# Token-shift product of the FFN mixing stage moved from the vector engine to the scalar engine, with the waits of the mixing pipeline rearranged

A Trainium2 kernel in raw Bass, reviewed for correctness before it was run.

## The reference

~~~python
import numpy as np
import jax
import jax.numpy as jnp
def _softmax(x, axis=-1):
    return jax.nn.softmax(x, axis=axis)
def _gelu(x):
    return jax.nn.gelu(x, approximate=True)
def _silu(x):
    return jax.nn.silu(x)
def _sigmoid(x):
    return jax.nn.sigmoid(x)
def _layernorm(x, axis=-1, eps=1e-05):
    m = jnp.mean(x, axis=axis, keepdims=True)
    v = jnp.var(x, axis=axis, keepdims=True)
    return (x - m) / jnp.sqrt(v + eps)
def _scatter_add(tgt, idx, src, axis=0):
    return tgt.at[idx].add(src)
def _segment_sum(src, seg, n):
    return jax.ops.segment_sum(src, seg, n)
kernel_name = 'mk_xattn_ffn_d1_seqx_r2_5da952'
def setup_inputs(seed: int=0):
    np.random.seed(seed)
    _w = jnp.asarray
    def _rec_inputs():
        import jax
        import jax.numpy as jnp
        _rk = jax.random.key(seed)
        x = -0.0003929 + 0.9999 * jax.random.normal(jax.random.fold_in(_rk, 1), (16, 512, 512), jnp.float32)
        _lenS = 512 - jax.random.randint(jax.random.fold_in(_rk, 7), (16,), 0, max(1, 512 // 4) + 1, jnp.int32)
        _lenS2 = 512 - jax.random.randint(jax.random.fold_in(_rk, 8), (16,), 0, max(1, 512 // 4) + 1, jnp.int32)
        _ctx_2048P = jax.random.normal(jax.random.fold_in(_rk, 11), (16, 16, 1024), jnp.float32)
        _ctx_2048c = jax.random.dirichlet(jax.random.fold_in(_rk, 511), 0.3 * jnp.ones((16,), jnp.float32), (16, 512))
        _ctx_2048t = jnp.einsum('bsk,bkd->bsd', _ctx_2048c, _ctx_2048P)
        _ctx_2048t = _ctx_2048t * jax.lax.rsqrt(jnp.mean(jnp.square(_ctx_2048t)) + 1e-12) * 0.953939
        ctx_2048 = 4.13588e-05 + 0.999923 * (_ctx_2048t + 0.3 * jax.random.normal(jax.random.fold_in(_rk, 611), (16, 512, 1024), jnp.float32))
        _validS = jnp.arange(512)[None, :] < _lenS[:, None]
        _validS2 = jnp.arange(512)[None, :] < _lenS2[:, None]
        _causal = jnp.tril(jnp.ones((512, 512), dtype=bool))
        mask_BxS2_if0 = jnp.where(jnp.ones((16, 512), dtype=bool), 4, 0).astype(jnp.int32)
        return (x, ctx_2048, mask_BxS2_if0)
    x, ctx_2048, mask_BxS2_if0 = _rec_inputs()
    def _L0_xattn_setup():
        import jax, jax.numpy as jnp
        import numpy as np
        B, L, P = (4, 2048, 512)
        D_MODEL = 512
        D_GLOBAL = 1024
        HEADDIM = 32
        EPSILON = 0.001
        RMS_EPS = 1e-05
        def rmsnorm(x, g, eps=RMS_EPS):
            var = jnp.mean(jnp.square(x), axis=-1, keepdims=True)
            return x * jax.lax.rsqrt(var + eps) * g
        def _hnet_depool(h, h_patch_full, patch_lens):
            h_patch = h_patch_full[..., :D_MODEL]
            bsz, plen = (h_patch.shape[0], h_patch.shape[1])
            seqlen = h.shape[1]
            logp = jnp.full((bsz, plen), -EPSILON, dtype=jnp.float32)
            bidx = jnp.cumsum(patch_lens, axis=1) - 1
            boundary_mask = jnp.zeros((bsz, seqlen), dtype=jnp.int32)
            boundary_mask = boundary_mask.at[jnp.arange(bsz)[:, None], bidx].set(1)
            dt = (-jnp.log(-jnp.expm1(logp))).astype(h_patch.dtype)
            x = h_patch / dt[..., None]
            n_heads = D_MODEL // HEADDIM
            A = -jnp.ones((n_heads,), dtype=jnp.float32)
            bcoef = jnp.exp(logp).astype(h_patch.dtype)
            x4 = x.reshape(bsz, plen, n_heads, HEADDIM)
            a = jnp.exp(dt[:, :, None] * A[None, None, :])
            u = (dt * bcoef)[:, :, None, None] * x4
            a_b = jnp.broadcast_to(a[..., None], u.shape)
            def comb(lft, rgt):
                aL, uL = lft
                aR, uR = rgt
                return (aL * aR, uL * aR + uR)
            _, s = jax.lax.associative_scan(comb, (a_b, u), axis=1)
            depool = s.reshape(bsz, plen, D_MODEL)
            plug = jnp.clip(jnp.cumsum(boundary_mask, axis=1) - 1, 0, plen - 1)
            depool_out = depool[jnp.arange(bsz)[:, None], plug]
            return depool_out + h
        key = jax.random.key(seed)
        k1, k2, k3, k4 = jax.random.split(key, 4)
        embeds = jax.random.normal(k1, (B, L, D_MODEL), dtype=jnp.float32)
        patch_embeds = jax.random.normal(k2, (B, P, D_GLOBAL), dtype=jnp.float32)
        patch_lens = jnp.full((B, P), L // P, dtype=jnp.int64)
        W_in = jax.random.normal(k3, (D_MODEL, D_MODEL), dtype=jnp.float32) * 0.02
        b_in = jnp.zeros((D_MODEL,), dtype=jnp.float32)
        g_res = jnp.ones((D_MODEL,), dtype=jnp.float32)
        g_init = jnp.ones((D_GLOBAL,), dtype=jnp.float32)
        return {'embeds': embeds, 'patch_embeds': patch_embeds, 'patch_lens': patch_lens, 'W_in': W_in, 'b_in': b_in, 'g_res': g_res, 'g_init': g_init}
    _L0_xattn_all = _L0_xattn_setup()
    _L0_xattn_in = {k: v for k, v in _L0_xattn_all.items() if k in ('W_in', 'b_in', 'g_res', 'g_init')}
    del _L0_xattn_all
    def _L0_ffn_setup():
        import jax, jax.numpy as jnp
        import numpy as np
        DIM = 512
        def _reference_tuple_inner(x, W_r, W_k, W_v, mu_r, mu_k):
            B, T, C = x.shape
            x_prev = jnp.concatenate([jnp.zeros((B, 1, C), x.dtype), x[:, :-1, :]], axis=1)
            xr = mu_r * x + (1.0 - mu_r) * x_prev
            xk = mu_k * x + (1.0 - mu_k) * x_prev
            r = jax.nn.sigmoid(jnp.einsum('btc,dc->btd', xr, W_r))
            k = jnp.einsum('btc,dc->btd', xk, W_k)
            k_act = jnp.square(jax.nn.relu(k))
            out = r * jnp.einsum('btc,dc->btd', k_act, W_v)
            new_state = x[:, -1, :]
            return (out, new_state)
        key = jax.random.key(seed)
        ks = jax.random.split(key, 6)
        B, T, C = (8, 1024, DIM)
        x = jax.random.normal(ks[0], (B, T, C), dtype=jnp.float32)
        s = 1.0 / np.sqrt(C)
        W_r = jax.random.uniform(ks[1], (C, C), jnp.float32, -s, s)
        W_k = jax.random.uniform(ks[2], (C, C), jnp.float32, -s, s)
        W_v = jax.random.uniform(ks[3], (C, C), jnp.float32, -s, s)
        mu_r = jax.random.uniform(ks[4], (C,), jnp.float32)
        mu_k = jax.random.uniform(ks[5], (C,), jnp.float32)
        return {'x': x, 'W_r': W_r, 'W_k': W_k, 'W_v': W_v, 'mu_r': mu_r, 'mu_k': mu_k}
    _L0_ffn_all = _L0_ffn_setup()
    _L0_ffn_in = {k: v for k, v in _L0_ffn_all.items() if k in ('W_r', 'W_k', 'W_v', 'mu_r', 'mu_k')}
    del _L0_ffn_all
    return {'x': x, 'ctx_2048': ctx_2048, 'mask_BxS2_if0': mask_BxS2_if0, 'L0_xattn_W_in': _L0_xattn_in['W_in'], 'L0_xattn_b_in': _L0_xattn_in['b_in'], 'L0_xattn_g_res': _L0_xattn_in['g_res'], 'L0_xattn_g_init': _L0_xattn_in['g_init'], 'L0_ffn_W_r': _L0_ffn_in['W_r'], 'L0_ffn_W_k': _L0_ffn_in['W_k'], 'L0_ffn_W_v': _L0_ffn_in['W_v'], 'L0_ffn_mu_r': _L0_ffn_in['mu_r'], 'L0_ffn_mu_k': _L0_ffn_in['mu_k']}
def reference(x, ctx_2048, mask_BxS2_if0, L0_xattn_W_in, L0_xattn_b_in, L0_xattn_g_res, L0_xattn_g_init, L0_ffn_W_r, L0_ffn_W_k, L0_ffn_W_v, L0_ffn_mu_r, L0_ffn_mu_k):
    import jax
    import jax.numpy as jnp
    def _L0_xattn_ref(embeds, patch_embeds, patch_lens, W_in, b_in, g_res, g_init):
        import jax, jax.numpy as jnp
        import numpy as np
        B, L, P = (4, 2048, 512)
        D_MODEL = 512
        D_GLOBAL = 1024
        HEADDIM = 32
        EPSILON = 0.001
        RMS_EPS = 1e-05
        def rmsnorm(x, g, eps=RMS_EPS):
            var = jnp.mean(jnp.square(x), axis=-1, keepdims=True)
            return x * jax.lax.rsqrt(var + eps) * g
        def _hnet_depool(h, h_patch_full, patch_lens):
            h_patch = h_patch_full[..., :D_MODEL]
            bsz, plen = (h_patch.shape[0], h_patch.shape[1])
            seqlen = h.shape[1]
            logp = jnp.full((bsz, plen), -EPSILON, dtype=jnp.float32)
            bidx = jnp.cumsum(patch_lens, axis=1) - 1
            boundary_mask = jnp.zeros((bsz, seqlen), dtype=jnp.int32)
            boundary_mask = boundary_mask.at[jnp.arange(bsz)[:, None], bidx].set(1)
            dt = (-jnp.log(-jnp.expm1(logp))).astype(h_patch.dtype)
            x = h_patch / dt[..., None]
            n_heads = D_MODEL // HEADDIM
            A = -jnp.ones((n_heads,), dtype=jnp.float32)
            bcoef = jnp.exp(logp).astype(h_patch.dtype)
            x4 = x.reshape(bsz, plen, n_heads, HEADDIM)
            a = jnp.exp(dt[:, :, None] * A[None, None, :])
            u = (dt * bcoef)[:, :, None, None] * x4
            a_b = jnp.broadcast_to(a[..., None], u.shape)
            def comb(lft, rgt):
                aL, uL = lft
                aR, uR = rgt
                return (aL * aR, uL * aR + uR)
            _, s = jax.lax.associative_scan(comb, (a_b, u), axis=1)
            depool = s.reshape(bsz, plen, D_MODEL)
            plug = jnp.clip(jnp.cumsum(boundary_mask, axis=1) - 1, 0, plen - 1)
            depool_out = depool[jnp.arange(bsz)[:, None], plug]
            return depool_out + h
        h = rmsnorm(embeds, g_res)
        h = jnp.einsum('bld,ed->ble', h, W_in) + b_in
        h_patch = rmsnorm(patch_embeds, g_init)
        return _hnet_depool(h, h_patch, patch_lens)
    def _L0_ffn_ref(x, W_r, W_k, W_v, mu_r, mu_k):
        import jax, jax.numpy as jnp
        import numpy as np
        DIM = 512
        def _reference_tuple_inner(x, W_r, W_k, W_v, mu_r, mu_k):
            B, T, C = x.shape
            x_prev = jnp.concatenate([jnp.zeros((B, 1, C), x.dtype), x[:, :-1, :]], axis=1)
            xr = mu_r * x + (1.0 - mu_r) * x_prev
            xk = mu_k * x + (1.0 - mu_k) * x_prev
            r = jax.nn.sigmoid(jnp.einsum('btc,dc->btd', xr, W_r))
            k = jnp.einsum('btc,dc->btd', xk, W_k)
            k_act = jnp.square(jax.nn.relu(k))
            out = r * jnp.einsum('btc,dc->btd', k_act, W_v)
            new_state = x[:, -1, :]
            return (out, new_state)
        return _reference_tuple_inner(x, W_r, W_k, W_v, mu_r, mu_k)[0]
    x = x + _L0_xattn_ref(_layernorm(x, axis=-1), ctx_2048, mask_BxS2_if0, L0_xattn_W_in, L0_xattn_b_in, L0_xattn_g_res, L0_xattn_g_init)
    x = x + _L0_ffn_ref(_layernorm(x, axis=-1), L0_ffn_W_r, L0_ffn_W_k, L0_ffn_W_v, L0_ffn_mu_r, L0_ffn_mu_k)
    return x
_drawn_inputs = setup_inputs
def setup_inputs(seed=0):
    import zlib
    import numpy as np
    out = dict(_drawn_inputs(seed))
    spreads = {'L0_xattn_b_in': (0.0, 0.1), 'L0_xattn_g_res': (1.0, 0.2), 'L0_xattn_g_init': (1.0, 0.2)}
    factors = {'L0_ffn_W_r': 3.705, 'L0_ffn_mu_r': 8.0}
    for name, (base, spread) in spreads.items():
        noise = np.random.default_rng([zlib.crc32(name.encode()), seed]).standard_normal(out[name].shape)
        drawn = base * np.exp(spread * noise) if base else spread * noise
        out[name] = jnp.asarray(drawn.astype(out[name].dtype))
    for name, factor in factors.items():
        out[name] = (out[name] * factor).astype(out[name].dtype)
    return out
~~~

## The kernel before

This version passed the check below.

Parts that the change does not touch are left out, as marked.

~~~python
import math
from contextlib import ExitStack
import numpy as np
import concourse.bass as bass
from concourse import mybir
F32 = mybir.dt.float32
F32R = mybir.dt.float32r
BF16 = mybir.dt.bfloat16
I32 = mybir.dt.int32
U32 = mybir.dt.uint32
ALU = mybir.AluOpType
ACT = mybir.ActivationFunctionType
P = 128
LN_EPS = 1e-5
RMS_EPS = 1e-5
EPSILON = 0.001
RING = 3
class Batch:
    def __init__(self, q, off):
        self.q, self.off = q + off // RING if isinstance(q, int) else q, off
        if isinstance(q, int):
            self.off = off % RING
# ... lines 23 to 30 left out
    def exists(self, count):
        return not self.fixed or 0 <= self.number() < count
def reached(eng, semaphore, batch, per_batch, done):
    value = batch.number() * per_batch + done
    if isinstance(value, int) and value <= 0:
        return
    eng.wait_ge(semaphore, value)
# ... lines 38 to 56 left out
def build(nc, x, x_turned, ctx, patch_lens, w_in, b_in, g_res, g_init, w_r, w_k, w_v, mu_r, mu_k, out):
    B, S, D = x.shape
    DG = ctx.shape[2]
    C = D // P
    T = S // P
    H16, W32 = 16, 32
    LAST = B - 1
    SCAN = 3
    assert D == 512 and S == 512 and DG == 2 * D and B == 16 and H16 * W32 == S
    powers = decay_powers()
    input_gain = math.exp(-EPSILON)
    with ExitStack() as stack:
        def sb(name, shape, dt=F32):
            return stack.enter_context(nc.sbuf_tensor(name, shape, dt))
        def sem(name):
            return stack.enter_context(nc.semaphore(name))
        def sems(names):
            return [sem(name) for name in names.split()]
        bank = [stack.enter_context(nc.psum_tensor(f"bank{i}", [P, 512], F32)) for i in range(8)]
        mask_rows = nc.dram_tensor("mask_rows", [B, S], F32, kind="Internal").ap()
        s_rows = nc.dram_tensor("s_rows", [S, D], F32, kind="Internal").ap()
        wt_hi = [sb(f"w{n}_hi", [P, C, D], F32R) for n in "irkv"]
        wt_lo = [sb(f"w{n}_lo", [P, C, D], F32R) for n in "irkv"]
        WIN, WR, WK, WV = range(4)
# ... lines 81 to 83 left out
        normed = sb("normed", [P, T, D])
        turned = sb("turned", [P, C, S + 1])
        xk_hi, xk_lo = sb("xk_hi", [P, C, S], F32R), sb("xk_lo", [P, C, S], F32R)
        xr_hi, xr_lo = sb("xr_hi", [P, C, S], F32R), sb("xr_lo", [P, C, S], F32R)
        gate = sb("gate", [P, T, D])
        scratch = sb("scratch", [P, 4, S])
        ctx_rows = sb("ctx_rows", [P, DG])
        u = sb("u", [P, D])
# ... lines 92 to 98 left out
        decay_hi, decay_lo = sb("decay_hi", [P, 2, P], F32R), sb("decay_lo", [P, 2, P], F32R)
        mus = sb("mus", [P, 4, C])
        g_cols = sb("g_cols", [P, C])
        count_i = sb("count_i", [P, W32], I32)
# ... lines 103 to 115 left out
        mask_b, ones_b, sums_b, plug_b = (far_scanned[0:B, :], normed[0:B, 1, :], normed[0:B, 2, :], normed[0:B, 3, :])
        low_hot = scratch[:, 0:2, :].rearrange("p a b -> p (a b)").bitcast(BF16).rearrange("p (n w) -> p n w", w=W32)
        high_hot = scratch[:, 2, :].bitcast(BF16).rearrange("p (n h) -> p n h", h=H16)
        def f32(ap):
            return ap.bitcast(F32)
        staged = [gate, turned[:, :, 1:S + 1], ring[2], gate]
        lens_loaded, bias_loaded, g_ctx_loaded, mus_loaded, g_loaded = sems("lens_loaded bias_loaded g_ctx_loaded mus_loaded g_loaded")
        w_loaded = [sem(f"w_loaded{i}") for i in range(4)]
        x_loaded = [sem(f"x_loaded{i}") for i in range(RING)]
        xt_loaded, ctx_loaded = sems("xt_loaded ctx_loaded")
        half_ready, ident_ready, average_ready, counts_ready, decay_ready, decay_hi_ready, decay_lo_ready = sems(
            "half_ready ident_ready average_ready counts_ready decay_ready decay_hi_ready decay_lo_ready")
        zero_ready, ones_ready, zeros_ready, s_zeroed, g_ready, mus_ready = sems("zero_ready ones_ready zeros_ready s_zeroed g_ready mus_ready")
        pad_ready, plug_step, index_turned, hots_ready, mask_counted, mask_copied, mask_stored, mask_loaded = sems(
            "pad_ready plug_step index_turned hots_ready mask_counted mask_copied mask_stored mask_loaded")
# ... lines 131 to 140 left out
        far_carried, far_s, far_copied, far_stored, far_over = sems("far_carried far_s far_copied far_stored far_over")
        bn_b_done, mv_b_done, v_b_done, rs_b_done, yn_ready, yn_turned, yt_ready = sems(
            "bn_b_done mv_b_done v_b_done rs_b_done yn_ready yn_turned yt_ready")
        carried, mixed, mix_hi_ready, mix_lo_ready = sems("carried mixed mix_hi_ready mix_lo_ready")
        r_done, gate_ready, k_done, relu_ready, square_ready, ka_hi_ready, ka_lo_ready = sems(
            "r_done gate_ready k_done relu_ready square_ready ka_hi_ready ka_lo_ready")
        v_done, gated, out_ready = sems("v_done gated out_ready")
        stored = [sem(f"stored{t}") for t in range(T)]
        dve_passed, pool_passed = sems("dve_passed pool_passed")
        def tile(t):
            return slice(t * P, (t + 1) * P)
        def is_first(b, n=0):
            return b.fixed and b.number() == n
        def is_last(b):
            return b.fixed and b.number() == LAST
        def ka(b):
            return (xt_hi, xt_lo) if is_last(b) else (xr_hi, xr_lo)
        def scan_bank(b):
            return bank[4 + SCAN if is_first(b, 1) else SCAN]
        def first_bank(b, t):
            return bank[4 + t if is_first(b) else t]
        def mix_row(b, i):
            return (1 - i // C if is_last(b) else i // C), i % C
        x_rows = x.rearrange("b (t p) d -> b p t d", p=P)
        xt_rows = x_turned.rearrange("b (c p) s -> b p c s", p=P)
# ... lines 166 to 170 left out
        SHIFTS = [1 << k for k in range(S.bit_length() - 1)]
        PAD = S // 2
        INDEX_STEP = len(SHIFTS) + 4
        PLUG_STEP = INDEX_STEP + 3 + 2
        block = stack.enter_context(nc.Block())
        @block.sync
        def _(sp):
# ... lines 178 to 206 left out
            def iteration(b):
                new = b.plus(2)
                if new.exists(B) and not is_first(new, 1):
                    reached(sp, xt_lo_ready, new.plus(-1), 2, 2)
                    load_xt(new)
                    reached(sp, out_ready, b.plus(-1), T, T)
                    if is_first(new, 2):
                        sp.wait_ge(w_lo_ready[WK], C)
                    load_x(new)
# ... lines 216 to 225 left out
        def _(pool):
# ... lines 227 to 236 left out
            def make_decay():
                nc.gpsimd.memset(decay[:, :, :], 0.0).then_inc(decay_ready, 1)
                steps = 1
                for k, value in enumerate(powers):
                    for which, base in ((0, 0), (1, P)):
                        pool.wait_ge(decay_ready, max(steps - 1, 1))
                        nc.gpsimd.affine_select(out=decay[:, which, :], in_=decay[:, which, :],
                                                compare_op=ALU.not_equal, fill=value, base=base - k,
                                                pattern=[[1, P]], channel_multiplier=-1).then_inc(decay_ready, 1)
# ... lines 246 to 268 left out
            def far(b):
                n = far_count(pool, b)
                with pool.If(n[0] > 0):
                    for c in range(1, T):
                        done = n[1] * (T - 1) + c
                        if c == 1:
                            reached(pool, u_ready, b, 1, 1)
                        else:
                            pool.wait_ge(far_u, done - 1)
                        hold(pool, pool_passed)
# ... lines 279 to 287 left out
            def add_patches(b):
                if not is_first(b):
                    reached(pool, dep_added, b.plus(-1), T * 16, T * 16)
                nc.gpsimd.tensor_copy(patch_now[:, :], patch_of[:, bass.ds(b.number(), 1), :].rearrange("p a t -> p (a t)")
# ... lines 292 to 296 left out
                for t in range(T):
                    pool.indirect_dma_start(ring[b.slot][:, t, :], None, s_rows[:, :],
                                            bass.IndirectOffsetOnAxis(ap=patch_now[:, t:t + 1], axis=0),
                                            compute_op=ALU.add).then_inc(dep_added, 16)
# ... lines 301 to 303 left out
            def iteration(b):
                nxt, new = b.plus(1), b.plus(2)
                if nxt.exists(B):
                    root_b(nxt)
                if is_first(b):
                    root_c(new)
                    root_a(new)
                elif new.exists(B) and not is_first(new, 1):
                    root_a(new)
                    root_c(new)
# ... lines 314 to 316 left out
                if new.exists(B):
                    far(new)
                    add_patches(new)
                if is_first(nxt):
                    root_a(new)
                    weight_lo(WK)
# ... lines 323 to 346 left out
        def _(pe):
# ... lines 348 to 351 left out
            def project_tile(b, t, c):
                last = product(first_bank(b, t)[:, :], xt_hi[:, c, tile(t)], xt_lo[:, c, tile(t)],
                               wt_hi[WIN][:, c, :], wt_lo[WIN][:, c, :], c == 0, c == C - 1)
                if c == C - 1:
                    last.then_inc(proj_done, 1)
                elif is_first(b) and c == C // 2 - 1 and t == T - 1:
                    last.then_inc(first_half_read, 1)
            def project(b):
                for t in range(T):
                    reached(pe, yt_ready, b.plus(-1), T, t + 1)
                    if t == 0:
                        reached(pe, xt_lo_ready, b, 2, 2)
# ... lines 364 to 369 left out
            def far(b):
                n = far_count(pe, b)
                with pe.If(n[0] > 0):
                    for c in range(1, T):
                        done = n[1] * (T - 1) + c
                        if c > 1:
                            pe.wait_ge(far_copied, done - 1)
                        else:
                            reached(pe, s_copied, b, 1, 1)
                        product(scan_bank(b)[:, :], decay_hi[:, 1, :], decay_lo[:, 1, :], u_hi[:, :], u_lo[:, :],
# ... lines 380 to 383 left out
            def gate_product(b):
                order = [(t, c) for t in range(T) for c in range(C)]
                if is_first(b):
                    order = [(t, c) for c in range(C) for t in range(T)]
                for t, c in order:
                    if c == 0:
                        reached(pe, gated, b.plus(-1), T, t + 1)
                    if t == 0:
                        reached(pe, mix_lo_ready, b, 2 * C, c + 1 + (C if is_last(b) else 0))
                        if is_first(b):
                            pe.wait_ge(w_lo_ready[WR], C)
                    last = product(bank[4 + t][:, :], xr_hi[:, c, tile(t)], xr_lo[:, c, tile(t)],
# ... lines 396 to 398 left out
            def key_product(b):
                for m in range(C):
                    if is_first(b):
                        pe.wait_ge(w_lo_ready[WK], C)
                    if is_last(b):
                        reached(pe, yt_ready, b, T, T)
                    else:
                        reached(pe, x2_ready, b.plus(1), T, m + 1)
                    for c in range(C):
                        if m == 0:
                            reached(pe, mix_lo_ready, b, 2 * C, c + 1 + (0 if is_last(b) else C))
                        last = product(bank[m][:, :], wt_hi[WK][:, c, tile(m)], wt_lo[WK][:, c, tile(m)],
                                       xk_hi[:, c, :], xk_lo[:, c, :], c == 0, c == C - 1)
                    last.then_inc(k_done, 1)
            def value_product(b, t, first, last):
                ka_hi, ka_lo = ka(b)
                if first == 0:
                    reached(pe, gate_ready, b, T, t + 1)
                    if is_first(b) and t == 0:
                        pe.wait_ge(w_lo_ready[WV], C)
                for m in range(first, last):
                    if t == 0:
                        reached(pe, ka_lo_ready, b, C, m + 1)
                    done = product(bank[4 + t][:, :], ka_hi[:, m, tile(t)], ka_lo[:, m, tile(t)],
                                   wt_hi[WV][:, m, :], wt_lo[WV][:, m, :], m == 0, m == C - 1)
                if last == C:
                    done.then_inc(v_done, 1)
            def turn(b):
                for t in range(T):
                    reached(pe, yn_ready, b, T, t + 1)
                    if b.plus(-1).exists(B):
                        reached(pe, relu_ready, b.plus(-1), C, t + 1)
                    if t == SCAN and b.plus(1).exists(B):
                        reached(pe, s_copied, b.plus(1), 1, 1)
                        reached(pe, far_over, b.plus(1), 1, 1)
# ... lines 434 to 437 left out
            def iteration(b):
                nxt, new = b.plus(1), b.plus(2)
                if is_first(nxt):
                    first_steps(new)
                    return
                if nxt.exists(B) and not is_first(nxt, 1):
                    project(nxt)
                if b.exists(B) and not is_last(b):
                    gate_product(b)
                    key_product(b)
# ... lines 448 to 458 left out
                if new.exists(B):
                    scan(new)
                    far(new)
                if b.exists(B) and not is_last(b):
                    for t in range(2, T):
                        value_product(b, t, 0, C)
                if nxt.exists(B) and not is_last(nxt):
                    turn(nxt)
            def first_steps(b):
# ... lines 468 to 497 left out
            last.then_inc(mask_counted, 1)
            pe.wait_ge(decay_lo_ready, 1)
            scan(Batch(0, 0))
            for c in range(C):
                reached(pe, xt_lo_ready, Batch(0, 0), 2, c // 2 + 1)
                pe.wait_ge(w_lo_ready[WIN], c + 1)
                for t in range(T):
                    project_tile(Batch(0, 0), t, c)
                    if c == 0 and t == 1:
                        pe.wait_ge(plug_step, PLUG_STEP)
                        for j in range(T):
                            nc.tensor.transpose(bank[0][:, j * B:(j + 1) * B], plug_b[:, tile(j)], ident[0:B, 0:B])
                        nc.tensor.matmul(bank[1][0:1, 0:B], plug_b[:, S - 1:S], ident[0:B, 0:B], start=True,
                                         stop=True).then_inc(plug_turned, 1)
                if c == 2:
                    pe.wait_ge(table_ready, 2)
                    far(Batch(0, 0))
            batches(pe, iteration, B)
        @block.scalar
        def _(act):
            def copy(to, of):
                return nc.scalar.activation(to, of, ACT.Copy)
            def weight_hi(w):
                for c in range(C):
                    if w == WIN:
                        act.wait_ge(w_centred, c + 1)
                    else:
                        act.wait_ge(w_loaded[w], 16)
                    copy(wt_hi[w][:, c, :], staged[w][:, c, :]).then_inc(w_hi_ready[w], 1)
            def x_hi(b, n):
                reached(act, xt_loaded, b, 16, 16)
                if is_first(b, 1) and n == 0:
                    act.wait_ge(first_half_read, 1)
                else:
                    reached(act, proj_done, b.plus(-1), T, T)
                copy(xt_hi[:, 2 * n:2 * n + 2, :], xt[:, 2 * n:2 * n + 2, :]).then_inc(xt_hi_ready, 1)
            def u_high(b):
                reached(act, u_ready, b, 1, 1)
                reached(act, far_over, b.plus(-1), 1, 1)
                reached(act, s_done, b.plus(-1), 1, 1)
                copy(u_hi[:, :], u[:, :]).then_inc(u_hi_ready, 1)
            def store_scan(b):
                reached(act, s_copied, b, 1, 1)
                reached(act, dep_added, b.plus(-1), T * 16, T * 16)
                act.dma_start(s_rows[0:P, :], scanned[:, :]).then_inc(s_stored, 16)
            def mix_hi(b, first, last):
                for i in range(first, last):
                    which, c = mix_row(b, i)
                    reached(act, mixed, b, 2 * C, i + 1)
                    if i == 0:
                        reached(act, k_done, b.plus(-1), C, C)
                    if which == 0 and c == 0:
                        reached(act, v_done, b.plus(-1), T, T)
                    copy((xr_hi, xk_hi)[which][:, c, :], scratch[:, 2 + i % 2, :]).then_inc(mix_hi_ready, 1)
            def gates(b):
                for t in range(T):
                    reached(act, r_done, b, T, t + 1)
                    reached(act, stored[t], b, 16, 0)
                    if is_first(b):
                        act.wait_ge(w_lo_ready[WV], C)
                    nc.scalar.activation(gate[:, t, :], bank[4 + t][:, :], ACT.Sigmoid).then_inc(gate_ready, 1)
            def squares(b):
                for m in range(C):
                    reached(act, k_done, b, C, m + 1)
                    if m == 0:
                        reached(act, mix_lo_ready, b, 2 * C, 2 * C)
                    if m >= 2:
                        reached(act, ka_lo_ready, b, C, m - 1)
                    nc.scalar.activation(scratch[:, m % 2, :], bank[m][:, :], ACT.Relu).then_inc(relu_ready, 1)
                    reached(act, relu_ready, b, C, m + 1)
                    nc.scalar.activation(scratch[:, 2 + m % 2, :], scratch[:, m % 2, :], ACT.Square).then_inc(square_ready, 1)
                    reached(act, square_ready, b, C, m + 1)
                    copy(ka(b)[0][:, m, :], scratch[:, 2 + m % 2, :]).then_inc(ka_hi_ready, 1)
            def turned_out(b):
                for t in range(T):
                    reached(act, yn_turned, b, T, t + 1)
                    if t == 0:
                        reached(act, mix_lo_ready, b.plus(-1), 2 * C, 2 * C)
                        if is_first(b):
                            act.wait_ge(w_lo_ready[WR], C)
                    copy(turned[:, :, 1 + t * P:1 + (t + 1) * P],
                         first_bank(b, t)[:, :].rearrange("p (c n) -> p c n", c=C)).then_inc(yt_ready, 1)
            def iteration(b):
                nxt, new = b.plus(1), b.plus(2)
                if b.exists(B):
                    if is_last(b):
                        mix_hi(b, C, 2 * C)
                        squares(b)
                        gates(b)
                    else:
                        mix_hi(b, 0, 2 * C)
                        gates(b)
                if is_first(b):
                    squares(b)
                    u_high(new)
                if new.exists(B) and not is_first(new, 1):
                    x_hi(new, 0)
                    x_hi(new, 1)
                if b.exists(B) and not is_last(b) and not is_first(b):
                    squares(b)
                if is_last(nxt):
                    turned_out(nxt)
                    mix_hi(nxt, 0, C)
                if is_first(nxt):
                    x_hi(new, 1)
                    u_high(new)
# ... lines 604 to 607 left out
                elif new.exists(B):
                    if not is_first(b):
                        u_high(new)
                    store_scan(new)
                if nxt.exists(B) and not is_last(nxt) and not is_first(nxt):
                    turned_out(nxt)
            act.dma_start(g_cols[:, :], g_res.rearrange("(c p) -> p c", p=P),
# ... lines 615 to 617 left out
            for n, mu in enumerate((mu_r, mu_k)):
                act.dma_start(mus[:, n, :], mu.rearrange("(c p) -> p c", p=P),
                              allow_slow_non_contiguous=True).then_inc(mus_loaded, 16)
            act.wait_ge(zeros_ready, 1)
            copy(turned[:, :, 0:1], scanned[:, 0:C].unsqueeze(2)).then_inc(zero_ready, 1)
            for n in range(1, T):
                act.dma_start(s_rows[tile(n), :], scanned[:, :]).then_inc(s_zeroed, 16)
            act.wait_ge(g_loaded, 16)
            act.wait_ge(w_loaded[WIN], 16)
            for c in range(C):
                nc.scalar.activation(staged[WIN][:, c, :], staged[WIN][:, c, :], ACT.Copy,
                                     scale=g_cols[:, c:c + 1]).then_inc(g_applied, 1)
            x_hi(Batch(0, 0), 0)
            x_hi(Batch(0, 0), 1)
            act.wait_ge(g_ctx_loaded, 16)
            nc.scalar.activation(g_ctx[:, :], g_ctx[:, :], ACT.Copy, scale=input_gain).then_inc(g_ready, 1)
            act.wait_ge(decay_ready, 2 * len(powers) + 1)
            copy(decay_hi[:, :, :], decay[:, :, :]).then_inc(decay_hi_ready, 1)
# ... lines 636 to 642 left out
        def _(dve):
# ... lines 644 to 664 left out
            def stats_a(b, first=0):
# ... lines 666 to 672 left out
                nc.vector.tensor_scalar(v_a[:, b.slot, :], mv_a[:, :, 1], 1.0 + RMS_EPS, RMS_EPS * LN_EPS,
                                        ALU.mult, ALU.add).then_inc(v_a_done, 1)
            def stats_c(b):
                reached(dve, ctx_loaded, b, 16, 16)
                for h in range(2):
                    nc.vector.bn_stats(bn_c[:, 6 * h:6 * h + 6], ctx_rows[:, h * D:(h + 1) * D]).then_inc(bn_c_done, 1)
                reached(dve, bn_c_done, b, 2, 2)
                hold(dve, dve_passed)
                nc.vector.bn_aggr(mv_c[:, :], bn_c[:, :]).then_inc(mv_c_done, 1)
                reached(dve, mv_c_done, b, 1, 1)
                nc.vector.scalar_tensor_tensor(v_c[:, 0:1], mv_c[:, 0:1], mv_c[:, 0:1], mv_c[:, 1:2],
                                               ALU.mult, ALU.add).then_inc(ms_c_done, 1)
                reached(dve, ms_c_done, b, 1, 1)
                nc.vector.tensor_scalar(v_c[:, 1:2], v_c[:, 0:1], RMS_EPS, None, ALU.add).then_inc(v_c_done, 1)
            def scan_input(b):
                reached(dve, rs_c_done, b, 1, 1)
                reached(dve, u_lo_ready, b.plus(-1), 1, 1)
                nc.vector.scalar_tensor_tensor(u[:, :], ctx_rows[:, 0:D], rs_c[:, :], g_ctx[:, :],
                                               ALU.mult, ALU.mult).then_inc(u_ready, 1)
            def far(b):
                n = far_count(dve, b)
                with dve.If(n[0] > 0):
                    for c in range(1, T):
                        done = n[1] * (T - 1) + c
                        dve.wait_ge(far_loaded, done * 16)
                        for h in range(2):
                            nc.vector.bn_stats(bn_c[:, 6 * h:6 * h + 6], ctx_rows[:, h * D:(h + 1) * D]).then_inc(far_bn, 1)
                        dve.wait_ge(far_bn, done * 2)
                        hold(dve, dve_passed)
                        nc.vector.bn_aggr(mv_c[:, :], bn_c[:, :]).then_inc(far_mv, 1)
                        dve.wait_ge(far_mv, done)
                        nc.vector.scalar_tensor_tensor(v_c[:, 0:1], mv_c[:, 0:1], mv_c[:, 0:1], mv_c[:, 1:2],
                                                       ALU.mult, ALU.add).then_inc(far_ms, 1)
                        dve.wait_ge(far_ms, done)
                        nc.vector.tensor_scalar(v_c[:, 1:2], v_c[:, 0:1], RMS_EPS, None, ALU.add).then_inc(far_v, 1)
                        dve.wait_ge(far_rs, done)
                        nc.vector.scalar_tensor_tensor(u[:, :], ctx_rows[:, 0:D], rs_c[:, :], g_ctx[:, :],
                                                       ALU.mult, ALU.mult).then_inc(far_u, 1)
                        dve.wait_ge(far_u, done)
                        dve.wait_ge(far_carried, done)
                        nc.vector.tensor_copy(u_hi[:, :], u[:, :]).then_inc(far_u_hi, 1)
                        dve.wait_ge(far_u_hi, done)
                        low(u_lo[:, :], u[:, :], f32(u_hi[:, :])).then_inc(far_u_lo, 1)
                        dve.wait_ge(far_s, done)
                        if c > 1:
                            dve.wait_ge(far_stored, (done - 1) * 16)
                        nc.vector.tensor_tensor(far_scanned[:, :], scan_bank(b)[:, :], bias[:, :],
                                                ALU.add).then_inc(far_copied, 1)
                    dve.wait_ge(far_copied, n[1] * (T - 1) + T - 1)
                    hold(dve, dve_passed)
            def carry(b, i):
                which, c = mix_row(b, i)
                nc.vector.tensor_scalar(scratch[:, i % 2, :], turned[:, c, 0:S], mus[:, 2 + which, c:c + 1], None,
                                        ALU.mult).then_inc(carried, 1)
            def mix(b, i):
                which, c = mix_row(b, i)
                reached(dve, carried, b, 2 * C, i + 1)
                nc.vector.scalar_tensor_tensor(scratch[:, 2 + i % 2, :], turned[:, c, 1:S + 1],
                                               mus[:, which, c:c + 1], scratch[:, i % 2, :],
                                               ALU.mult, ALU.add).then_inc(mixed, 1)
            def mix_low(b, i):
                which, c = mix_row(b, i)
                reached(dve, mix_hi_ready, b, 2 * C, i + 1)
                hi, lo = ((xr_hi, xr_lo), (xk_hi, xk_lo))[which]
                low(lo[:, c, :], scratch[:, 2 + i % 2, :], f32(hi[:, c, :])).then_inc(mix_lo_ready, 1)
            def mixing(b, first, last):
                for i in range(first, last):
                    if i == 0:
                        reached(dve, yt_ready, b, T, T)
                        carry(b, 0)
                    else:
                        reached(dve, mixed, b, 2 * C, i)
                    if i + 1 < 2 * C and not (is_first(b) and i == 0):
                        carry(b, i + 1)
                    if i >= 2:
                        reached(dve, mix_lo_ready, b, 2 * C, i - 1)
                    mix(b, i)
                    if is_first(b) and i == 0:
                        carry(b, i + 1)
                        mix_low(b, i)
                        continue
                    if i >= (2 if is_first(b) else 1):
                        mix_low(b, i - 1)
                if last == 2 * C:
                    mix_low(b, last - 1)
            def add_x(b, t):
                reached(dve, proj_done, b, T, t + 1)
                if t == 0:
                    reached(dve, dep_added, b, T * 16, T * 16)
                    reached(dve, rs_a_done, b, 1, 1)
                nc.vector.scalar_tensor_tensor(ring[b.slot][:, t, :], first_bank(b, t)[:, :], rs_a[:, t, :],
                                               ring[b.slot][:, t, :], ALU.mult, ALU.add).then_inc(x2_ready, 1)
            def stats_b(b):
                for t in range(T):
                    reached(dve, x2_ready, b, T, t + 1)
                    nc.vector.bn_stats(bn_b[:, t, :], ring[b.slot][:, t, :]).then_inc(bn_b_done, 1)
                reached(dve, bn_b_done, b, T, T)
                hold(dve, dve_passed)
                for t in range(T):
                    nc.vector.bn_aggr(mv_b[:, t, :], bn_b[:, t, :]).then_inc(mv_b_done, 1)
                reached(dve, mv_b_done, b, T, T)
                nc.vector.tensor_scalar(v_b[:, :, 0], mv_b[:, :, 1], LN_EPS, None, ALU.add).then_inc(v_b_done, 1)
            def norm_b(b):
                reached(dve, rs_b_done, b, 1, 1)
                reached(dve, yn_turned, b.plus(-1), T, T)
                for t in range(T):
                    nc.vector.tensor_scalar(normed[:, t, :], ring[b.slot][:, t, :], mv_b[:, t, 0:1], rs_b[:, t, :],
                                            ALU.subtract, ALU.mult).then_inc(yn_ready, 1)
            def gating(b, t):
                reached(dve, v_done, b, T, t + 1)
                reached(dve, gate_ready, b, T, t + 1)
                nc.vector.tensor_tensor(gate[:, t, :], bank[4 + t][:, :], gate[:, t, :], ALU.mult).then_inc(gated, 1)
            def ka_low(b, m):
                ka_hi, ka_lo = ka(b)
                reached(dve, ka_hi_ready, b, C, m + 1)
                low(ka_lo[:, m, :], scratch[:, 2 + m % 2, :], f32(ka_hi[:, m, :])).then_inc(ka_lo_ready, 1)
            def iteration(b):
                nxt, new = b.plus(1), b.plus(2)
                if is_first(nxt):
                    for t in range(T):
                        add_x(nxt, t)
                        if t == 0:
                            scan_input(new)
                        if t == 2:
                            u_low(new)
                    stats_b(nxt)
                    scan_out(new)
# ... lines 800 to 804 left out
                if b.exists(B):
                    mixing(b, C if is_last(b) else 0, 2 * C if is_last(b) else C + 1)
                if nxt.exists(B):
                    add_x(nxt, 0)
                    add_x(nxt, 1)
                if b.exists(B) and not is_last(b):
                    mixing(b, C + 1, 2 * C - 1)
                if nxt.exists(B):
                    add_x(nxt, 2)
                if b.exists(B) and not is_last(b):
                    mixing(b, 2 * C - 1, 2 * C)
                if nxt.exists(B):
                    add_x(nxt, 3)
                    stats_b(nxt)
                if is_first(b):
                    ka_low(b, 0)
                    stats_c(new)
# ... lines 822 to 868 left out
            for shift in SHIFTS:
                step(nc.vector.tensor_tensor(there[:, PAD:PAD + S], here[:, PAD:PAD + S],
                                             here[:, PAD - shift:PAD + S - shift], ALU.add))
                here, there = there, here
            step(nc.vector.tensor_scalar(index_f, here[:, PAD:PAD + S], -1.0, None, ALU.add))
            step(nc.vector.tensor_scalar(index_s, index_f, 0.0, float(S), ALU.is_lt, ALU.mult))
            step(nc.vector.tensor_tensor(index_s, index_f, index_s, ALU.add))
            step(nc.vector.tensor_scalar(index_f, index_s, -1.0, float(2 * S - 1), ALU.max, ALU.min))
# ... lines 877 to 879 left out
            step(nc.vector.tensor_copy(index_i[:, 0, :], bank[1][:, 0:T * B]))
            step(nc.vector.tensor_scalar(index_i[:, 1, :], index_i[:, 0, :], 5, None, ALU.arith_shift_right))
            step(nc.vector.tensor_scalar(index_i[:, 2, :], index_i[:, 0, :], W32 - 1, None, ALU.bitwise_and))
            nc.vector.tensor_tensor(high_hot, index_i[:, 1, :].unsqueeze(2).to_broadcast([P, T * B, H16]),
                                    count_i[:, 0:H16].unsqueeze(1).to_broadcast([P, T * B, H16]),
# ... lines 885 to 889 left out
            dve.wait_ge(mask_counted, 1)
            nc.vector.tensor_scalar(mask, bank[0][0:H16, :], 1.0, None, ALU.min).then_inc(mask_copied, 1)
            dve.wait_ge(g_ready, 1)
            scan_input(Batch(0, 0))
# ... lines 894 to 906 left out
            dve.wait_ge(ones_ready, 1)
            step(nc.vector.tensor_tensor_scan(sums_b, ones_b, mask_b, 0.0, ALU.mult, ALU.add))
            step(nc.vector.tensor_scalar(plug_b, sums_b, -1.0, 0.0, ALU.add, ALU.max))
            assert steps[0] == PLUG_STEP
            statistics_a(Batch(0, 0), 0)
            dve.wait_ge(plug_turned, 1)
            nc.vector.tensor_copy(patch_of[:, :, :],
                                  bank[0][:, 0:T * B].rearrange("p (t b) -> p b t", b=B)).then_inc(patches_ready, 1)
            step(nc.vector.tensor_scalar(far_f[:, 0, :], bank[1][0:1, 0:B], float(P), None, ALU.is_ge))
            step(nc.vector.tensor_tensor_scan(far_f[:, 1, :], ones_b[0:1, 0:B], far_f[:, 0, :], 0.0, ALU.mult, ALU.add))
            step(nc.vector.tensor_tensor(far_f[:, 2, :], far_f[:, 1, :], far_f[:, 0, :], ALU.subtract))
            nc.vector.tensor_copy(far_table[:, 0:B], far_f[:, 0, :]).then_inc(table_ready, 1)
# ... lines 919 to 923 left out
            dve.wait_ge(mus_loaded, 32)
            nc.vector.tensor_scalar(mus[:, 2:4, :], mus[:, 0:2, :], -1.0, 1.0, ALU.mult, ALU.add).then_inc(mus_ready, 1)
            dve.wait_ge(mus_ready, 1)
            dve.wait_ge(zero_ready, 1)
            x_lo(Batch(0, 1), 0)
            statistics_a(Batch(0, 1), 0)
# ... lines 930 to 932 left out
_INS = ["x", "ctx_2048", "mask_BxS2_if0", "L0_xattn_W_in", "L0_xattn_b_in", "L0_xattn_g_res", "L0_xattn_g_init",
        "L0_ffn_W_r", "L0_ffn_W_k", "L0_ffn_W_v", "L0_ffn_mu_r", "L0_ffn_mu_k"]
_TURNED = {"L0_xattn_W_in", "L0_ffn_W_r", "L0_ffn_W_k", "L0_ffn_W_v"}
def layouts(inputs):
    arrays = {}
    for name in _INS:
        a = np.asarray(inputs[name])
        arrays[f"in_{name}"] = np.ascontiguousarray(a.T if name in _TURNED else a)
        if name == "x":
            arrays["in_x_turned"] = np.ascontiguousarray(a.transpose(0, 2, 1))
    return arrays
def kernel(**inputs):
# ... lines 945 to 948 left out
    args = [nc.dram_tensor(name, a.shape, mybir.dt.from_np(a.dtype), kind="ExternalInput").ap()
            for name, a in arrays.items()]
    args.append(nc.dram_tensor("out_0", arrays["in_x"].shape, F32, kind="ExternalOutput").ap())
# ... lines 952 to 955 left out
~~~

## The change

The mixing stage forms mu * x + (1 - mu) * x_prev for eight row blocks per batch. The change hands the first product, (1 - mu) * x_prev, to the scalar engine as a Copy activation with a per-partition scale, which frees the vector engine for the fused multiply-add and the low-part split. The scalar engine computes product i+1 before it takes the high part of block i, so the two engines run as a two-slot pipeline through `scratch`. The first batch's special order goes away, and the vector engine gains one wait that replaces what its own products used to imply.

~~~diff
--- before.py
+++ after.py
@@ -539,10 +539,24 @@
             def store_scan(b):
                 reached(act, s_copied, b, 1, 1)
                 reached(act, dep_added, b.plus(-1), T * 16, T * 16)
                 act.dma_start(s_rows[0:P, :], scanned[:, :]).then_inc(s_stored, 16)
+            def carry(b, i):
+                which, c = mix_row(b, i)
+                if i >= 2:
+                    reached(act, mixed, b, 2 * C, i - 1)
+                nc.scalar.activation(scratch[:, i % 2, :], turned[:, c, 0:S], ACT.Copy,
+                                     scale=mus[:, 2 + which, c:c + 1]).then_inc(carried, 1)
             def mix_hi(b, first, last):
                 for i in range(first, last):
+                    if i == 0:
+                        reached(act, yt_ready, b, T, T)
+                        if is_first(b):
+                            act.wait_ge(mus_ready, 1)
+                            act.wait_ge(zero_ready, 1)
+                        carry(b, 0)
+                    if i + 1 < 2 * C:
+                        carry(b, i + 1)
                     which, c = mix_row(b, i)
                     reached(act, mixed, b, 2 * C, i + 1)
                     if i == 0:
                         reached(act, k_done, b.plus(-1), C, C)
@@ -719,12 +733,8 @@
                         nc.vector.tensor_tensor(far_scanned[:, :], scan_bank(b)[:, :], bias[:, :],
                                                 ALU.add).then_inc(far_copied, 1)
                     dve.wait_ge(far_copied, n[1] * (T - 1) + T - 1)
                     hold(dve, dve_passed)
-            def carry(b, i):
-                which, c = mix_row(b, i)
-                nc.vector.tensor_scalar(scratch[:, i % 2, :], turned[:, c, 0:S], mus[:, 2 + which, c:c + 1], None,
-                                        ALU.mult).then_inc(carried, 1)
             def mix(b, i):
                 which, c = mix_row(b, i)
                 reached(dve, carried, b, 2 * C, i + 1)
                 nc.vector.scalar_tensor_tensor(scratch[:, 2 + i % 2, :], turned[:, c, 1:S + 1],
@@ -738,21 +748,13 @@
             def mixing(b, first, last):
                 for i in range(first, last):
                     if i == 0:
                         reached(dve, yt_ready, b, T, T)
-                        carry(b, 0)
-                    else:
-                        reached(dve, mixed, b, 2 * C, i)
-                    if i + 1 < 2 * C and not (is_first(b) and i == 0):
-                        carry(b, i + 1)
+                        reached(dve, ka_lo_ready, b.plus(-1), C, C)
                     if i >= 2:
                         reached(dve, mix_lo_ready, b, 2 * C, i - 1)
                     mix(b, i)
-                    if is_first(b) and i == 0:
-                        carry(b, i + 1)
-                        mix_low(b, i)
-                        continue
-                    if i >= (2 if is_first(b) else 1):
+                    if i >= 1:
                         mix_low(b, i - 1)
                 if last == 2 * C:
                     mix_low(b, last - 1)
             def add_x(b, t):
~~~

## The check

The check is the build for the chip, then a run in the instruction-level simulator with its race detector on. The run must end, and the outputs must be finite and agree with the reference within bounds. The ways it can end:

A. it passes
B. a data race: two accesses to the same memory (SBUF, PSUM or DRAM) that nothing orders, a PSUM bank conflict among them
C. a semaphore race: a wait that different increments can meet, or an increment or clear that is not ordered with a wait and can change what the wait sees
D. deadlock or hang: instructions wait on each other for ever, whether the build finds the cycle, the simulator stops, or the run times out
E. NaN or inf turns up in an output or on the way
F. wrong values: finite, but they differ from the reference by more than the check allows
G. a read of memory that was never written or still holds another tile's data, or an access out of bounds
H. the build refuses the kernel: no space, an operand or instruction that the hardware rules do not allow, or a check of the builder such as low-precision accumulation
I. the chip stops the program with an error

## The review, before the run

**Slots 0 and 1 of `scratch` (highest risk).** ACT now writes them in `carry`, and DVE reads them in `mix`.
- RAW: `mix` keeps `reached(dve, carried, b, 2 * C, i + 1)`.
- WAR: carry(i) reuses the slot read by mix(i-2), whose completion is `mixed` = i-1. The code waits for exactly that under `if i >= 2`.
- For i = 0 and 1 the earlier users are the previous batch's Relu writes and Square reads, all on ACT. `squares` waits for `square_ready` at m+1 on every trip, so they have finished.
- The previous batch's `mix` reads are covered because `squares` waits for `mix_lo_ready` at 2C.
- In batch 0 the earlier content is `low_hot`. DVE waits for `mask_counted` before `norm_b`. ACT reaches `carry` through `yn_ready`, `yn_turned` and its own `yt_ready`, so the chain is closed.

**Slots 2 and 3.** DVE used to wait on its own `carried`, which implied that its earlier `ka_low` reads were over. `carried` now comes from ACT, so this implication is gone.
- The added `reached(dve, ka_lo_ready, b.plus(-1), C, C)` replaces it for both slots.
- In batch 0 the value is -4 + 4 = 0 and `reached` returns early.
- Inside a batch, mix(i) waits for `mix_lo_ready` i-1, so mix_low(i-2) and the ACT copy before it are done.
- The removed `mixed` self-wait protected only the DVE `carry`. mix_low(i-1) still sees mix(i-1) through `mix_hi_ready`, because the ACT copy waits for `mixed`.

**`turned`.** ACT reads what it wrote itself in `turned_out`. The new `yt_ready` wait at T covers that, and `zero_ready` covers column 0. The next overwrite waits for `mix_lo_ready` 2C, which follows every `mix` and so every `carry`.

**`mus[:, 2:4]`.** DVE writes it in the prologue, and ACT waits for `mus_ready` in batch 0. Later batches follow in program order.

**Counts.** `carry` runs once for i = 0 and once for each i+1 < 8, giving 8 per batch as before. The last batch splits into mix_hi(0, 4), which issues carries 0 to 4, and mix_hi(4, 8), which issues 5 to 7. That is 8 again, with no overlap. Only ACT increments `carried`, in program order.

**Last batch.** carry(4) writes slot 0 ahead of the second half. On ACT, `squares` of batch 14 precedes `turned_out(nxt)` and `mix_hi(nxt, 0, C)`. `squares` of batch 15 comes after mix_hi(4, 8). Nothing clobbers the slot in between.

**Deadlock.** ACT at trip i issues carry(i+1) before it waits for `mixed` i+1. mix(0) and mix(1) need carries 0 and 1, both issued before copy 0. carry(2) follows copy 0, and mix(2) already needed copy 0 through mix_low(0). For later i, carry(i) follows copy i-2, which mix(i) also needed already. No new cycle appears.

DVE's `add_x` calls inside the mixing wait for PE projection, which the shown PE order issues without later mixing, and for patches, which GpSimd issues. Dropping the first batch's order delays mix_low(0) behind mix(1). mix(1) needs only carry(1), so this affects timing alone. `gate_product(0)` gets its fourth low part at i = C, inside `mixing(b, 0, C + 1)`.

**Build and numerics.** `ACT.Copy` with a `[P, 1]` fp32 `scale` is already used with `g_cols`. The shapes are [128, 512] on both sides. The Trainium skill's page "ScalarE: Activation LUTs" describes scale and bias as one fp32 fused multiply-add with a single rounding, so a zero-bias product should match the old one closely.

**Least trust.** The hidden placement of `ka_low` before `mixing(nxt, 0, C)` for the last batch deserves it. If `ka_low` came later, the new self-wait would hang. The old code would then have hung too or, if only ka_low(2) and ka_low(3) came later, overwritten slot 2 before ka_low(2) read it, and the old code passed. Hidden calls to the deleted DVE `carry` are also unlikely, since the old `mixing` already issued all eight.

Chances: A 89, B 4, C 1, D 3, E 0.5, F 1, G 0.5, H 1, I 0.

Forecast: A.

## The result

The version passed the check. It also gave the right result on a Trainium2 chip.

## An earlier try

An earlier version of this change failed with a data race:

~~~text
RaceCondition: Single-core race (core 0)
WRITE(scratch) without proper synchronization with prior op READ(scratch) which is DVE instruction #961, but this WRITE is only synchronized with DVE instructions through #960.
Prior Instruction I-6378 : DVE TensorTensor wait:S[ka_hi_ready]>=59 out=[dt.float32r@xr_lo_set+1024:[[2048, 128], [1, 512]]] in=[dt.float32@scratch_set+1024:[[2048, 128], [1, 512]], dt.float32@xr_hi_set+1024:[[2048, 128], [1, 512]]] op=AluOpType.subtract  update:S[ka_lo_ready]++1
Current Instruction I-6383 : DVE TensorScalarPtr wait:S[carried]>=121 out=[dt.float32@scratch_set+1024:[[2048, 128], [1, 512]]] in=[dt.float32@turned_set+1:[[2052, 128], [1, 512]], dt.float32@mus_set+4:[[16, 128], [1, 1]], dt.float32@scratch_set:[[2048, 128], [1, 512]]] op0=AluOpType.mult reverse0=False op1=AluOpType.add reverse1=False apply_transpose=False is_tensor_scalar_addr=False is_scalar_tensor_tensor=True is_tensor_tensor_scan=False negate_second_output=False  update:S[mixed]++1
~~~

From that version to this one:

~~~diff
--- before.py
+++ after.py
@@ -743,18 +743,19 @@
             def mix_low(b, i):
                 which, c = mix_row(b, i)
                 reached(dve, mix_hi_ready, b, 2 * C, i + 1)
                 hi, lo = ((xr_hi, xr_lo), (xk_hi, xk_lo))[which]
                 low(lo[:, c, :], scratch[:, 2 + i % 2, :], f32(hi[:, c, :])).then_inc(mix_lo_ready, 1)
             def mixing(b, first, last):
                 for i in range(first, last):
                     if i == 0:
                         reached(dve, yt_ready, b, T, T)
+                        reached(dve, ka_lo_ready, b.plus(-1), C, C)
                     if i >= 2:
                         reached(dve, mix_lo_ready, b, 2 * C, i - 1)
                     mix(b, i)
                     if i >= 1:
                         mix_low(b, i - 1)
                 if last == 2 * C:
                     mix_low(b, last - 1)
             def add_x(b, t):
                 reached(dve, proj_done, b, T, t + 1)
~~~

## Which parts matter

Each of these was run through the same check:

- the change without its part at lines 543 to 545 (from `def mix_hi(b, first, last):`) of the kernel before: deadlocked ("DeadlockException: Deadlock detected! / simulate(): machine quiescent with 16 timeline(s) still parked — deadlock: /   core 0 I-1662: parked on SemWait { wait: SyncWait { sync_type: semaphore, id: 195, ant_name: Some("mix_lo_ready"), wait_mode: sem_ge_imm, wait_value: Some(1), wait_reg: None }, receive_overhead_ns: 12 }")
- the change without its part at lines 723 to 726 (from `def carry(b, i):`) of the kernel before: passed the check

## Why

**Slots 2 and 3 of `scratch`, which the earlier try decides.** Before the change, DVE made the product itself. `mix` then waited on `carried`, a count its own engine had just raised, and so it also came after older DVE reads. Once ACT raises `carried`, that side effect is gone.

The earlier try lacked only one line, and the tool reported a race. The write waits for `S[carried]>=121`. As 121 = 15·8 + 1, it is `mix` at i = 0 of batch 15. The read waits for `S[ka_hi_ready]>=59`. As 59 = 14·4 + 3, it is `ka_low` at m = 2 of batch 14. Both touch `scratch_set+1024`, which is slot 2.

The report shows that ACT's increment of `carried` did not supply the order. In `squares` ACT waits for `ka_lo_ready` only to m - 1, which is 2 of batch 14's four at m = 3, so that wait leaves m = 2 and m = 3 uncovered. That fits "only synchronized with DVE instructions through #960".

The line `reached(dve, ka_lo_ready, b.plus(-1), C, C)` closes this. For batch 15 it waits for 14·4 + 4 = 60, which covers slot 2 (59) and slot 3 (60). A count of 59 would leave `ka_low(3)` against `mix(1)` without this order (not run). In code order both reads stand before the wait: the report lists `ka_low(2)` before the write, and a wait for 60 placed ahead of `ka_low(3)` could not have ended.

**Slots 0 and 1.** ACT writes them in `carry`, and DVE reads them in `mix`. Reading them is ordered by `reached(dve, carried, b, 2 * C, i + 1)`. Reuse is ordered twice. `carry(i)` waits for `mixed` at i - 1, and the copy two blocks back already waited for the same count. So the wait inside `carry` looks redundant at the current placement. It would matter if `carry` were issued further ahead (not run). Against the previous batch's Relu and Square, ACT has waited for `square_ready` after each Square. In the other direction, `squares` waits for `mix_lo_ready` at 2·C before its first Relu.

**`carried` counts.** `mix_hi` raises it once for i = 0 and once for each i + 1 < 8, eight per batch. In the last batch the split gives five and then three.

The run without the part inside `mix_hi` shows what these calls carry. In DVE code order `mix(0)` comes first and `mix_low(0)` later. `mix(0)` waits for `carried` at 1, which no printed instruction then raises. `mix_low(0)`, the first to raise `mix_lo_ready`, is never reached. The quoted park on `mix_lo_ready` with `wait_value: Some(1)` fits `gate_product` of batch 0 at c = 0. This is a missing producer, not a cycle.

**Pipeline order.** Carries 0 and 1 are issued before copy 0. `carry(i)` follows copy i - 2, which DVE already needs before `mix(i)` through `mix_low(i - 2)`. Issuing `carry(1)` only after copy 1 would hang, since copy 1 needs `mix(1)` (not run).

**The removed DVE `carry`.** Leaving that definition in place passed, so removing it is tidying only.

**Not settled.** No run isolates the ACT waits on `yt_ready`, `mus_ready` and `zero_ready`, or the `mixed` wait inside `carry`. The earlier try reports one race; whether slot 3 would also have been reported is not shown. That batch 15 is the exposed one may come from its first half being mixed one trip early, as ACT does after `if is_last(nxt):`; the DVE side of that is left out.

## On a chip

This version also gave the right result on a Trainium2 chip, so that run is no longer open; one run does not show every timing. The VectorE page of the Trainium skill ("VectorE: DVE Perf Modes") measures stale same-engine reads after writes without a semaphore. The earlier try's hazard is a write after a read, and nothing shown says whether it would corrupt data on the chip.

## The review in hindsight

The forecast was right. The deciding step was: "DVE used to wait on its own `carried`, which implied that its earlier `ka_low` reads were over." The review then matched the lost order to the added `ka_lo_ready` wait and covered both slots with it. The earlier try fails at this place when that line is absent.

Its least-trusted place was the hidden order of `ka_low` and the last batch's first mixing. Its argument from the passing old version is borne out by the order of the two instructions in the race report and by the pass.

It rightly credits the reuse of slots 0 and 1 to the wait under `if i >= 2`. It leaves out that ACT's copy two blocks earlier already waited for the same `mixed` count, so program order on ACT appears to close that place even without the line (not run). The conclusion does not change.

## What to carry to other kernels

When a producer moves to another engine, list what its semaphore proved beyond its own data. A wait on a count raised by the same engine can also order older reads of a reused buffer, and that order can leave with the producer. Look for the old readers of each slot the consumer overwrites, and check that something the overwriting instruction waits for covers the last of those readers. Also check that every removed increment is issued somewhere else, because the run without the new calls deadlocked.
